# A change to a kernel

A Trainium2 kernel in raw Bass. Each change is traced through the code before it is run; then its result is given, and at the end why.

## The inputs

From the reference program:

~~~python
kernel_name = 'mk_adj_preln_d2_adj_512_d3a94c'
~~~

The reference program's inputs, by name, type and shape:

~~~text
x: float32 [128, 128, 512]
adj: bool [128, 128, 128]
L0_gnn_map_w: float32 [512, 512]
L0_gnn_map_b: float32 [512]
L0_gnn_q_w: float32 [512, 512]
L0_gnn_q_b: float32 [512]
L0_gnn_k_w: float32 [512, 512]
L0_gnn_k_b: float32 [512]
L0_gnn_gcn_map_w: float32 [512, 512]
L0_gnn_gcn_map_b: float32 [512]
L0_gnn_gcn_W: float32 [64, 64]
L1_gnn_Wq: float32 [512, 256]
L1_gnn_Wk: float32 [512, 256]
L1_gnn_Wv: float32 [512, 256]
L1_gnn_Wo: float32 [256, 512]
L1_gnn_bo: float32 [512]
~~~

## The kernel

This version passes the check below. Parts that the changes do not touch are left out, as marked.

~~~python
from contextlib import ExitStack
import numpy as np
import concourse.bass as bass
from concourse import mybir
from concourse.alu_op_type import AluOpType as ALU
ACT = mybir.ActivationFunctionType
AX_X = mybir.AxisListType.X
F32 = mybir.dt.float32
F32R = mybir.dt.float32r
BF16 = mybir.dt.bfloat16
F16 = mybir.dt.float16
I32 = mybir.dt.int32
U8 = mybir.dt.uint8
P = 128
B, D = 128, 512
KT = D // P
QUAD = 4
GROUPS = B // QUAD
DH = 64
H0, H1 = 8, 4
PAIRS0, PAIRS1 = H0 // 2, H1 // 2
INNER = H1 * DH
HB = 4
VW = DH + 2
# ... lines 25 to 28 left out
SCALE = DH ** -0.5
# ... lines 30 to 32 left out
FLOAT_MAX = 3.4028234e38
# ... lines 34 to 42 left out
def count(n):
    return BASE + n
def wait_apart(eng, sem, n, passed):
    eng.wait_ge(sem, n)
    eng.sem_inc(passed, 1)
# ... lines 48 to 66 left out
    link(tt(vh, v, minus_half, ALU.mult), plain=True)
# ... lines 68 to 77 left out
def layer_norm_factors(nc, pool, ln_chain, first, passed, st, consts):
# ... lines 79 to 82 left out
    link(tt(var, var, eps, ALU.add))
    rsqrt_steps(nc, link, rstd, var, vh, a, minus_half, three_halves)
    link(tt(nbias, mean, rstd, ALU.mult))
    link(tt(nbias, nbias, minus_one, ALU.mult))
def first_factors(nc, pool, bn_done, ln_chain, g, ln_st, consts, passed):
    pool.wait_ge(bn_done, count(2 * QUAD * (g + 1)))
# ... lines 89 to 99 stand in the diff
        ins = nc.gpsimd.memset(consts[:, n], value)
    ins.then_inc(sem, 1)
def rounds(eng, body, peeled=1):
# ... lines 103 to 106 left out
    for pair in range(pairs - peeled, pairs):
        last = pair == pairs - 1
        body(pair, 0, True, not last)
        body(pair, 1, not last, not last)
def split_products(pe, out, lhs_hi, lhs_lo, rhs_hi, rhs_lo, kts):
    last = None
# ... lines 113 to 123 left out
def layer0(nc, next_layer, next_weights, x, adj, map_w, map_wT, map_b, q_wT, q_b, k_wT, k_b, gmap_w, gmap_b, gcn_WT, x1):
    with ExitStack() as ctx:
        def sb(name, shape, dt=F32):
            return ctx.enter_context(nc.sbuf_tensor(name, shape, dt))
        def bank(name):
            return ctx.enter_context(nc.psum_tensor(name, [P, 512], F32))
        def sem(name):
            return ctx.enter_context(nc.semaphore(name))
        w_hi = {k: sb(f"w{k}_hi", [P, KT, D], F32R) for k in "qkmv"}
        w_lo = {k: sb(f"w{k}_lo", [P, KT, D], F32R) for k in "qkmv"}
        ident = next_layer["ident"]
        mb = sb("mb", [P, D])
        vb = sb("vb", [P, D])
        qb = sb("qb", [P, KT])
        kb = sb("kb", [P, KT])
# ... lines 139 to 145 stand in the diff
        gb_rows = qk[:, 5 * KT * D + P:5 * KT * D + P + KT * P].rearrange("p (k n) -> p k n", k=KT)
        hT_hi = sb("hT_hi", [P, KT, QUAD * P], F32R)
        hT_lo = sb("hT_lo", [P, KT, QUAD * P], F32R)
        xg = next_layer["xg"]
        h = sb("h", [P, 2, D])
        ln_st = next_layer["ln_st"]
        m_sb = sb("m_sb", [P, QUAD, D])
        bias_rows = m_sb[:, 0:2]
        sq = sb("sq", [P, D])
        norm_st = sb("norm_st", [P, 4, H0])
# ... lines 156 to 162 stand in the diff
        v_st = sb("v_st", [P, 4])
        v_scale = sb("v_scale", [P, 2])
# ... lines 165 to 167 left out
        mask = sb("mask", [P, 2, QUAD, P], BF16)
        bound = sb("bound", [P, 2, QUAD])
        negmax = sb("negmax", [P, 2, HB])
        zsum = sb("zsum", [P, 4, HB])
        probs = sb("probs", [P, HB, P])
        cprobs = sb("cprobs", [P, HB, P])
        cpT_hi = sb("cpT_hi", [P, HB, P], F16)
        cpT_lo = sb("cpT_lo", [P, HB, P], F16)
        epi_st = sb("epi_st", [P, 2, HB])
# ... lines 177 to 183 stand in the diff
        mapT_loaded, map_loaded, q_loaded, k_loaded, g_loaded = (sem(f"{n}_loaded") for n in ("mapT", "map", "q", "k", "g"))
        mask_loaded = [sem(f"mask_loaded{n}") for n in range(2)]
        xres_loaded = [sem(f"xres_loaded{n}") for n in range(2)]
# ... lines 187 to 200 stand in the diff
        v_bound, scale_chain, scale_done, sq_w_done = (sem(n) for n in ("v_bound", "scale_chain", "scale_done", "sq_w_done"))
        EPI_OPS = 4
        BIAS_STEPS = 1 + 2 * KT + 4
# ... lines 204 to 211 left out
        def _(sp):
# ... lines 213 to 235 left out
            def body(pair, par, proj, ahead):
# ... lines 237 to 242 left out
                for j in range(QUAD):
# ... lines 244 to 256 left out
                    wait_apart(sp, res_done, count(QUAD * t + j + 1), passed_sp)
                    sp.dma_start(x1t[t, j], o_sb[:, j % 2]).then_inc(o_stored[j % 2], 16)
            rounds(sp, body)
            for n in range(2):
                sp.wait_ge(o_stored[n], BASE + 16 * (B // 2))
        @block.gpsimd
        def _(pool):
            for s in (*pool_sems, *o_stored, next_layer["ln_chain"]):
# ... lines 265 to 271 stand in the diff
            nc.gpsimd.memset(exponent[:], EXPONENT_BITS).then_inc(s_ident, 1)
            nc.gpsimd.memset(ones_col[:], 1.0)
            small_constants(nc, consts, s_ident)
            pool.wait_ge(s_ident, 4)
            def convert_mask(pair, par):
                t = 2 * pair + par
                pool.wait_ge(mask_loaded[par], 16 * (pair + 1))
                pool.wait_ge(negmax_done, count(2 * QUAD * (t - 1)) if not isinstance(t, int) or t else BASE)
# ... lines 280 to 296 left out
            def add_residual(t, j):
                pool.wait_ge(xres_loaded[j % 2], 16 * (2 * t + j // 2 + 1))
                pool.wait_ge(epi_chain, count(EPI_OPS * (8 * t + 2 * j + 2)))
                nc.gpsimd.tensor_tensor(o_sb[:, j % 2], o_sb[:, j % 2], xres[:, j % 2], ALU.add).then_inc(res_done, 1)
            first_factors(nc, pool, bn_done, ln_chain, 0, ln_st, consts, passed_pool)
            convert_mask(0, 0)
# ... lines 303 to 310 stand in the diff
            link(nc.gpsimd.tensor_scalar(bound2, bound2, 1e-30, None, ALU.max))
            rsqrt_steps(nc, link, y, bound2, half, tmp, consts[:, 0, 0:1], consts[:, 1, 0:1])
            first_factors(nc, pool, bn_done, ln_chain, 1, ln_st, consts, passed_pool)
# ... lines 314 to 335 left out
        def _(act):
            for s in act_sems:
                act.sem_inc(s, BASE)
            def relu(g, j):
                act.wait_ge(ln_chain, count(LN_OPS * (QUAD * g + j + 1)))
                act.wait_ge(th_ready, count(QUAD * g + j - 1))
                nc.scalar.activation(h[:, j % 2], xg[:, j], ACT.Relu, bias=ln_st[:, j, 11:12],
                                     scale=ln_st[:, j, 10:11]).then_inc(relu_done, 1)
            def hT_high(g, j):
                act.wait_ge(th_ready, count(QUAD * g + j + 1))
                nc.scalar.copy(hT_hi[:, :, j * P:(j + 1) * P],
                               ps_th[:].rearrange("p (k n) -> p k n", k=KT)).then_inc(hhi_done, 1)
            def q_copy(g, par, b):
                act.wait_ge(pj_ready, count(16 * g + 2 * b + 1))
# ... lines 350 to 357 stand in the diff
                nc.scalar.activation(sq[:], m_sb[:, j], ACT.Square).then_inc(sq_done, 1)
            def nT_copy(g, j):
                act.wait_ge(tn_ready, count(QUAD * g + j + 1))
                nc.scalar.activation(nT[:, j % 2, 0], ps_tn[:].rearrange("p (k n) -> p k n", k=KT), ACT.Copy,
                                     scale=F16_SCALE).then_inc(nT_done, 1)
            def v_high(g, par, j):
                act.wait_ge(v_done, count(QUAD * g + j + 1))
                dst = v_hi[:, vslot(par, j)].rearrange("p (h c) -> p h c", h=H0)[:, :, 0:DH]
                nc.scalar.copy(dst, v32[:].rearrange("p (h c) -> p h c", h=H0)).then_inc(vhi_done, 1)
            def exps(t, u, epilogues_behind=1):
                n = 8 * t + u
                act.wait_ge(negmax_done, count(n + 1))
                act.wait_ge(cp_done, count(n))
# ... lines 371 to 377 stand in the diff
                n = 8 * t + u
                act.wait_ge(pt_ready, count(n + 1))
                act.wait_ge(av_ready, count(n))
                nc.scalar.activation(cpT_hi[:], ps_pt[:].rearrange("p (h n) -> p h n", h=HB), ACT.Copy,
                                     scale=F16_SCALE).then_inc(cph_done, 1)
            for n, kind in enumerate(["q"] * KT + ["k"] * KT + ["v"] * KT):
# ... lines 384 to 387 left out
                nc.scalar.activation(w_hi[kind][:, n % KT, :], ps_pj[n % 2][:], ACT.Copy,
                                     scale=SCALE if kind == "q" else 1.0).then_inc(prep_hi, 1)
            act.wait_ge(mapT_loaded, 16)
            nc.scalar.copy(w_hi["m"][:], raw_mapT).then_inc(prep_hi, 1)
# ... lines 392 to 398 stand in the diff
            for j in range(QUAD):
                if j < 3:
# ... lines 401 to 449 left out
        def _(dve):
            for s in (*dve_sems, next_layer["bn_done"]):
                dve.sem_inc(s, BASE)
            nc.vector.memset(gb_rows, 0.0).then_inc(prep_zero, 1)
            def stats(g, j):
                dve.wait_ge(x_loaded, 16 * (g + 1))
                row_stats(nc, dve, xg[:, j], ln_st[:, j], bn_done, count(2 * (QUAD * g + j)), passed_dve)
            def hT_low(g, j):
                dve.wait_ge(hhi_done, count(QUAD * g + j + 1))
# ... lines 459 to 468 stand in the diff
            def v_copy(g, par, j):
                dve.wait_ge(pj_ready, count(16 * g + 8 + 2 * j + 2))
                dve.wait_ge(vlo_done, count(QUAD * g + j))
                nc.vector.scalar_tensor_tensor(v32[:], ps_pj[1][:], v_scale[:, 0:1], vb[:], ALU.mult,
                                               ALU.add).then_inc(v_done, 1)
            def head_sums(g, j):
                dve.wait_ge(sq_done, count(QUAD * g + j + 1))
                nc.vector.tensor_reduce(norm_st[:, 0], sq[:].rearrange("p (h c) -> p h c", h=H0), AX_X,
                                        ALU.add).then_inc(sum_done, 1)
            def normalise(g, j):
                heads = m_sb[:, j].rearrange("p (h c) -> p h c", h=H0)
# ... lines 480 to 492 stand in the diff
                dve.wait_ge(cp_done, count(8 * t + u))
                mask_scores(nc, dve, s_ready, count(8 * t + u + 1), passed_dve, probs, ps_s, mask[:, par, u // 2],
                            negmax[:, u % 2]).then_inc(negmax_done, 1)
# ... lines 496 to 505 stand in the diff
                                               cpT_hi[:], ALU.mult, ALU.subtract).then_inc(cpl_done, 1)
            def epilogue(t, u):
                n = 8 * t + u
                j, half = u // 2, u % 2
                first = count(EPI_OPS * n)
                av = ps_av[:].rearrange("p (h n) -> p h n", h=HB)
# ... lines 512 to 533 left out
            for n, kind in enumerate(["q"] * KT + ["k"] * KT + ["v"] * KT):
# ... lines 535 to 541 left out
                if n == KT:
                    dve.wait_ge(const_loaded, 16 * 7)
                    dve.wait_ge(prep_zero, 2)
                    for b in range(KT):
                        ins = nc.vector.tensor_scalar(gb_rows[:, b], gb_rows[:, b], bcols[:, 3, b:b + 1], None, ALU.add)
                    ins.then_inc(prep_bias, 1)
                    mapped_bias(bias_rows[:, 0], raw_q, 1)
                if n == KT + 1:
                    mapped_bias(bias_rows[:, 1], raw_k, 1 + KT)
            dve.wait_ge(prep_hi, 3 * KT + 1)
            for kt in range(KT):
# ... lines 553 to 577 stand in the diff
            nc.vector.tensor_tensor(v_scale[:, 0:1].bitcast(I32), v_st[:, 1:2].bitcast(I32), exponent[:],
                                    ALU.bitwise_and).then_inc(scale_done, 1)
            dve.wait_ge(scale_done, 2)
            nc.vector.reciprocal(v_scale[:, 1:2], v_scale[:, 0:1])
            nc.vector.tensor_scalar(vb[:], vb[:], v_scale[:, 0:1], None, ALU.mult).then_inc(scale_done, 1)
            dve.wait_ge(scale_done, 3)
            for j in range(QUAD):
# ... lines 585 to 587 left out
                if j < 3:
                    head_sums(0, j)
# ... lines 590 to 610 stand in the diff
                        j = u - 2
                        dve.wait_ge(next_layer["x_loaded"][j], 16)
                        row_stats(nc, dve, xg[:, j], ln_st[:, j], next_layer["bn_done"], count(2 * j), passed_dve)
                cpT_low(t, 7)
                epilogue(t, 7)
            def body(pair, par, proj, ahead):
# ... lines 617 to 621 left out
                for u in range(8):
# ... lines 623 to 634 left out
                    if u == 0:
                        head_sums(t, 3)
# ... lines 637 to 647 stand in the diff
                        hT_low(t + 2, 3)
                    if u < 7 or proj:
# ... lines 650 to 653 left out
        def _(pe):
            for s in pe_sems:
                pe.sem_inc(s, BASE)
            def h_transpose(g, j):
                pe.wait_ge(relu_done, count(QUAD * g + j + 1))
                pe.wait_ge(hlo_done, count(QUAD * g + j))
                for kt in range(KT):
                    mm = nc.tensor.transpose(ps_th[:, kt * P:(kt + 1) * P], h[:, j % 2, kt * P:(kt + 1) * P], ident[:])
# ... lines 662 to 672 left out
            def by_node(kind, j, out):
                cols = slice(j * P, (j + 1) * P)
                split_products(nc.tensor, out, lambda k: hT_hi[:, k, cols], lambda k: hT_lo[:, k, cols],
                               lambda k: w_hi[kind][:, k, :], lambda k: w_lo[kind][:, k, :], KT).then_inc(pj_ready, 1)
            def project_q(g, b):
                if b == 0:
                    pe.wait_ge(hlo_done, count(QUAD * g + QUAD))
                    pe.wait_ge(m_done, count(QUAD * g))
                else:
                    pe.wait_ge(q_done, count(QUAD * g + b))
                by_channel("q", b, ps_pj[0][:])
            def project_k(g, b):
# ... lines 685 to 692 stand in the diff
                    pe.wait_ge(q_done, count(QUAD * g + QUAD))
                else:
                    pe.wait_ge(m_done, count(QUAD * g + j))
# ... lines 696 to 703 stand in the diff
            def scores(t, par, u):
                n = 8 * t + u
                j, half = u // 2, u % 2
# ... lines 707 to 730 stand in the diff
                pe.wait_ge(cpl_done, count(n))
                for hh in range(HB):
                    mm = nc.tensor.transpose(ps_pt[:, hh * P:(hh + 1) * P], cprobs[:, hh], ident[:])
                mm.then_inc(pt_ready, 1)
            def weigh_values(t, par, u):
                n = 8 * t + u
                j, half = u // 2, u % 2
                pe.wait_ge(cpl_done, count(n + 1))
                pe.wait_ge(epi_chain, count(EPI_OPS * n))
                pe.wait_ge(vlo_done, count(QUAD * t + j + 1))
# ... lines 741 to 747 stand in the diff
            for n in range(3 * KT):
                if n < QUAD:
# ... lines 750 to 761 left out
                rows = slice((n % KT) * P, (n % KT + 1) * P)
                if n < 2 * KT:
                    rhs = raw_q if n < KT else raw_k
                    for mk in range(KT):
                        mm = nc.tensor.matmul(out[:], raw_map[:, mk, rows], rhs[:, mk, :], start=(mk == 0), stop=(mk == KT - 1))
                else:
                    for pr in range(PAIRS0):
                        mm = nc.tensor.matmul(out[:, pr * P:(pr + 1) * P], raw_g[:, pr, rows], gw_bd, start=True, stop=True)
                mm.then_inc(prep_mm, 1)
# ... lines 771 to 780 stand in the diff
                project_q(0, b)
                project_k(0, b)
                if b == 0:
                    pe.wait_ge(sq_w_done, 1)
                    for kt in range(KT):
                        mm = nc.tensor.matmul(ps_pt[:], ones[:], w_squares[:, kt, :], start=(kt == 0), stop=(kt == KT - 1))
                    mm.then_inc(prep_mm, 1)
# ... lines 788 to 834 left out
def layer1(nc, prepared, x1, adj, bo, out):
    with ExitStack() as ctx:
        def sb(name, shape, dt=F32):
            return ctx.enter_context(nc.sbuf_tensor("l1_" + name, shape, dt))
        def bank(name):
            return ctx.enter_context(nc.psum_tensor("l1_" + name, [P, 512], F32))
        def sem(name):
            return ctx.enter_context(nc.semaphore("l1_" + name))
        widths = {"q": (KT, INNER), "k": (KT, INNER), "v": (KT, INNER), "o": (PAIRS1, D)}
        w_hi = {k: sb(f"w{k}_hi", [P, *s], F32R) for k, s in widths.items()}
        w_lo = {k: sb(f"w{k}_lo", [P, *s], F32R) for k, s in widths.items()}
        raw = {k: dst for k, (dst, _) in zip("qkvo", prepared["weights"])}
# ... lines 847 to 853 stand in the diff
        xg = prepared["xg"]
        h = sb("h", [P, 2, D])
# ... lines 856 to 858 left out
        mask = sb("mask", [P, 2, QUAD, P], BF16)
        negmax = sb("negmax", [P, 2, HB])
        zsum = sb("zsum", [P, 2, HB])
        rec = sb("rec", [P, HB])
        probs = sb("probs", [P, HB, P])
        nprobs = sb("nprobs", [P, HB, P])
        npT = sb("npT", [P, HB, P])
        aT_hi = sb("aT_hi", [P, PAIRS1, P], F32R)
# ... lines 867 to 873 stand in the diff
        x_loaded, bn_done, ln_chain = prepared["x_loaded"], prepared["bn_done"], prepared["ln_chain"]
# ... lines 875 to 887 stand in the diff
        xrt = x1.rearrange("(g j) p d -> g j p d", j=QUAD)
        adjt = adj.rearrange("(g j) p d -> g p j d", j=QUAD)
        outt = out.rearrange("(g j) p d -> g j p d", j=QUAD)
        block = ctx.enter_context(nc.Block())
        @block.sync
        def _(sp):
# ... lines 894 to 952 left out
        def _(act):
            for s in act_sems:
                act.sem_inc(s, BASE)
            def relu(g, j):
                act.wait_ge(ln_chain, count(LN_OPS * (QUAD * g + j + 1)))
                act.wait_ge(th_ready, count(QUAD * g + j - 1))
                nc.scalar.activation(h[:, j % 2], xg[:, j], ACT.Relu, bias=ln_st[:, j, 11:12],
                                     scale=ln_st[:, j, 10:11]).then_inc(relu_done, 1)
            def hT_high(g, par, j):
                act.wait_ge(th_ready, count(QUAD * g + j + 1))
                nc.scalar.copy(hT_hi[:, par, :, j * P:(j + 1) * P],
                               ps_th[:].rearrange("p (k n) -> p k n", k=KT)).then_inc(hhi_done, 1)
            def qk_copy(g, par, c):
                act.wait_ge(qk_ready, count(QUAD * g + c + 1))
# ... lines 967 to 973 stand in the diff
                act.wait_ge(np_done, count(n))
                for hh in range(HB):
                    last = nc.scalar.activation(probs[:, hh], probs[:, hh], ACT.Exp, bias=negmax[:, u % 2, hh:hh + 1], scale=-1.0,
                                                accum_out=zsum[:, u % 2, hh:hh + 1])
                last.then_inc(exp_done, 1)
# ... lines 979 to 1019 left out
        def _(dve):
            for s in dve_sems:
                dve.sem_inc(s, BASE)
            def stats(g, j):
                dve.wait_ge(x_loaded[j], 16 * (g + 1))
                row_stats(nc, dve, xg[:, j], ln_st[:, j], bn_done, count(2 * (QUAD * g + j)), passed_dve)
            def hT_low(g, par, j):
                dve.wait_ge(hhi_done, count(QUAD * g + j + 1))
# ... lines 1028 to 1036 stand in the diff
            def row_max(t, par, u):
                if u == 0:
                    dve.wait_ge(mask_ready, count(t + 1))
                dve.wait_ge(np_done, count(QUAD * t + u))
                mask_scores(nc, dve, s_ready, count(QUAD * t + u + 1), passed_dve, probs, ps_s, mask[:, par, u],
                            negmax[:, u % 2]).then_inc(negmax_done, 1)
# ... lines 1043 to 1055 left out
            def add_residual(t, u):
# ... lines 1057 to 1059 left out
                nc.vector.tensor_tensor(o_sb[:, u % 2], ps_o[:], xres[:, u % 2], ALU.add).then_inc(out_done, 1)
            for n, k in enumerate("qkvo"):
                dve.wait_ge(prep_hi, n + 1)
                nc.vector.scalar_tensor_tensor(w_lo[k][:], raw[k], SCALE if k == "q" else 1.0,
                                               w_hi[k][:].bitcast(F32), ALU.mult, ALU.subtract).then_inc(prep_lo, 1)
# ... lines 1065 to 1075 stand in the diff
                    stats(2, 0)
            row_max(0, 0, 0)
            stats(2, 1)
            normalise(0, 0)
            hT_low(2, 0, 0)
# ... lines 1081 to 1088 stand in the diff
                    if proj:
                        aT_low(t, u)
# ... lines 1091 to 1105 left out
        def _(pe):
            for s in pe_sems:
                pe.sem_inc(s, BASE)
            def h_transpose(g, j):
                pe.wait_ge(relu_done, count(QUAD * g + j + 1))
                pe.wait_ge(hlo_done, count(QUAD * g + j))
                for kt in range(KT):
                    mm = nc.tensor.transpose(ps_th[:, kt * P:(kt + 1) * P], h[:, j % 2, kt * P:(kt + 1) * P], ident[:])
                mm.then_inc(th_ready, 1)
            def project_qk(g, par, c):
# ... lines 1116 to 1123 stand in the diff
                cols = slice((c // 2) * P, (c // 2 + 1) * P)
                split_products(nc.tensor, ps_pj[0][:], lambda k: w_hi[kind][:, k, cols], lambda k: w_lo[kind][:, k, cols],
                               lambda k: hT_hi[:, par, k, :], lambda k: hT_lo[:, par, k, :], KT).then_inc(qk_ready, 1)
            def project_v(g, par, j):
                pe.wait_ge(hlo_done, count(QUAD * g + j + 1))
                pe.wait_ge(v_done, count(QUAD * g + j))
                cols = slice(j * P, (j + 1) * P)
                split_products(nc.tensor, ps_pj[1][:, 0:INNER], lambda k: hT_hi[:, par, k, cols], lambda k: hT_lo[:, par, k, cols],
                               lambda k: w_hi["v"][:, k, :], lambda k: w_lo["v"][:, k, :], KT).then_inc(vp_ready, 1)
            def scores(t, par, u):
                n = QUAD * t + u
# ... lines 1135 to 1146 stand in the diff
                pe.wait_ge(np_done, count(n + 1))
                pe.wait_ge(npT_done, count(n))
                for hh in range(HB):
                    mm = nc.tensor.transpose(ps_pt[:, hh * P:(hh + 1) * P], nprobs[:, hh], ident[:])
                mm.then_inc(pt_ready, 1)
            def weigh_values(t, par, u):
                n = QUAD * t + u
                pe.wait_ge(npT_done, count(n + 1))
                pe.wait_ge(alo_done, count(n))
                pe.wait_ge(v_done, count(n + 1))
# ... lines 1157 to 1163 stand in the diff
                pe.wait_ge(alo_done, count(n + 1))
                pe.wait_ge(out_done, count(n))
                split_products(nc.tensor, ps_o[:], lambda k: aT_hi[:, k, :], lambda k: aT_lo[:, k, :],
                               lambda k: w_hi["o"][:, k, :], lambda k: w_lo["o"][:, k, :], PAIRS1).then_inc(o_ready, 1)
            for j in range(QUAD):
                h_transpose(0, j)
            for c in range(QUAD):
                if c < 2:
                    pe.wait_ge(prep_lo, c + 1)
                project_qk(0, 0, c)
                if c == 0:
# ... lines 1175 to 1181 stand in the diff
            def body(pair, par, proj, ahead):
                t = 2 * pair + par
                for u in range(QUAD):
                    if proj:
                        project_qk(t + 1, 1 - par, u)
                    if not proj and u < QUAD - 1:
                        scores(t, par, u + 1)
# ... lines 1189 to 1194 left out
                    elif proj:
                        scores(t + 1, 1 - par, 0)
# ... lines 1197 to 1200 left out
            rounds(pe, body, peeled=2)
def build(nc, ap):
# ... lines 1203 to 1209 stand in the diff
            "weights": [(spaces[n].rearrange("p (k n) -> p k n", k=k), ctx.enter_context(nc.semaphore(f"l1_w{n}_loaded")))
                        for n, k in enumerate((KT, KT, KT, PAIRS1))],
            "ident": ctx.enter_context(nc.sbuf_tensor("ident", [P, P], F32)),
            "xg": ctx.enter_context(nc.sbuf_tensor("xg", [P, QUAD, D], F32)),
            "ln_st": ctx.enter_context(nc.sbuf_tensor("ln_st", [P, QUAD, 12], F32)),
            "x_loaded": [ctx.enter_context(nc.semaphore(f"l1_x_loaded{j}")) for j in range(QUAD)],
            "bn_done": ctx.enter_context(nc.semaphore("l1_bn_done")),
            "ln_chain": ctx.enter_context(nc.semaphore("l1_ln_chain")),
# ... lines 1218 to 1238 left out
~~~

## The check

Each version is built for the chip and then run in the instruction-level simulator with its race detector on. The run must end, and the outputs must be finite and agree with the reference within bounds. A version can fail by a data race, a semaphore race, a deadlock, NaN or inf, wrong values, a read of memory that it has not written, or a refusal by the build. The simulator fills memory that was never written with NaN and refuses most reads of bytes that still belong to an earlier tile.

## Change 1, to the kernel above

~~~diff
--- before.py
+++ after.py
@@ -89,11 +89,13 @@
     layer_norm_factors(nc, pool, ln_chain, count(LN_OPS * QUAD * g), passed, ln_st[:], consts)
     pool.wait_ge(ln_chain, count(LN_OPS * (QUAD * g + 1)))
     pool.sem_inc(ln_chain, LN_OPS * (QUAD - 1))
+def slot(hh):
+    return 2 * (hh % 2) + hh // 2
 def mask_scores(nc, dve, s_ready, n, passed, masked, scores, mask, negmax):
     wait_apart(dve, s_ready, n, passed)
-    for hh in range(HB):
-        last = nc.vector.tensor_tensor_reduce(masked[:, hh], scores[:, hh * P:(hh + 1) * P], mask, -1.0, FLOAT_MAX,
-                                              ALU.add, ALU.min, negmax[:, hh:hh + 1])
+    for i in range(HB):
+        last = nc.vector.tensor_tensor_reduce(masked[:, i], scores[:, i // 2, (i % 2) * P:(i % 2 + 1) * P], mask, -1.0,
+                                              FLOAT_MAX, ALU.add, ALU.min, negmax[:, i:i + 1])
     return last
 def small_constants(nc, consts, sem):
     for n, value in enumerate((-0.5, 1.5, LN_EPS, -1.0)):
@@ -139,7 +141,7 @@
         bcols = sb("bcols", [P, 4, KT])
         qk = next_layer["room"]
         q_sb = qk[:, 0:2 * KT * D].rearrange("p (g b n) -> p g b n", g=2, b=KT)
-        k_bd = qk[:, 2 * KT * D:].rearrange("p (g b s n) -> p g b s n", g=2, b=KT, s=2)
+        k_sb = qk[:, 2 * KT * D:4 * KT * D].rearrange("p (g b n) -> p g b n", g=2, b=KT)
         raw = [qk[:, n * KT * D:(n + 1) * KT * D].rearrange("p (k n) -> p k n", k=KT) for n in range(5)]
         raw_mapT, raw_map, raw_q, raw_k, raw_g = raw
         gw_bd = qk[:, 5 * KT * D:5 * KT * D + P]
@@ -156,7 +158,6 @@
         consts = sb("consts", [P, 4, H0])
         ones_col = sb("ones_col", [P, 1])
         nT = sb("nT", [P, 2, 2, KT, P], F16)
-        nT_bd = sb("nT_bd", [P, 2, 2, KT, 2, P], F16)
         v32 = sb("v32", [P, D])
         v_hi = sb("v_hi", [P, QUAD + 1, H0 * VW], F16)
         v_lo = sb("v_lo", [P, QUAD + 1, H0 * VW], F16)
@@ -177,7 +178,9 @@
         xres = sb("xres", [P, 2, D])
         o_sb = sb("o_sb", [P, 2, D])
         w_squares = o_sb[:].rearrange("p a n -> p (a n)").bitcast(BF16).rearrange("p (k n) -> p k n", k=KT)
-        ps_s, ps_c, ps_pt, ps_av = bank("ps_s"), bank("ps_c"), bank("ps_pt"), bank("ps_av")
+        ps_sc = ctx.enter_context(nc.psum_tensor("ps_sc", [P, 2, 512], F32))
+        ps_s, ps_c = ps_sc[:, :, 0:2 * P], ps_sc[:, :, 2 * P:]
+        ps_pt, ps_av = bank("ps_pt"), bank("ps_av")
         ps_pj = [bank("ps_pj0"), bank("ps_pj1")]
         ps_th, ps_tn = bank("ps_th"), bank("ps_tn")
         const_loaded, x_loaded = sem("const_loaded"), sem("x_loaded")
@@ -187,14 +190,14 @@
         o_stored = [sem(f"o_stored{n}") for n in range(2)]
         s_ident, prep_zero, prep_mm, prep_hi, prep_lo, prep_bias, prep_done = (
             sem(n) for n in ("s_ident", "prep_zero", "prep_mm", "prep_hi", "prep_lo", "prep_bias", "prep_done"))
-        th_ready, tn_ready, pj_ready, s_ready, c_ready, pt_ready, av_ready = pe_sems = [
-            sem(n) for n in ("th_ready", "tn_ready", "pj_ready", "s_ready", "c_ready", "pt_ready", "av_ready")]
-        relu_done, hhi_done, q_done, ka_done, sq_done, nT_done, exp_done, cph_done, vhi_done = act_sems = [
-            sem(n) for n in ("relu_done", "hhi_done", "q_done", "ka_done", "sq_done", "nT_done", "exp_done", "cph_done",
+        th_ready, tn_ready, pj_ready, s_ready, pt_ready, av_ready = pe_sems = [
+            sem(n) for n in ("th_ready", "tn_ready", "pj_ready", "s_ready", "pt_ready", "av_ready")]
+        relu_done, hhi_done, q_done, k_done, sq_done, nT_done, exp_done, cph_done, vhi_done = act_sems = [
+            sem(n) for n in ("relu_done", "hhi_done", "q_done", "k_done", "sq_done", "nT_done", "exp_done", "cph_done",
                              "vhi_done")]
-        bn_done, sum_done, n_done, epi_chain, hlo_done, kb_done, m_done, v_done, nlo_done, nbd_done, negmax_done, cp_done, cpl_done = dve_sems = [
-            sem(n) for n in ("bn_done", "sum_done", "n_done", "epi_chain", "hlo_done", "kb_done", "m_done", "v_done",
-                             "nlo_done", "nbd_done", "negmax_done", "cp_done", "cpl_done")]
+        bn_done, sum_done, n_done, epi_chain, hlo_done, m_done, v_done, nlo_done, negmax_done, cp_done, cpl_done = dve_sems = [
+            sem(n) for n in ("bn_done", "sum_done", "n_done", "epi_chain", "hlo_done", "m_done", "v_done",
+                             "nlo_done", "negmax_done", "cp_done", "cpl_done")]
         passed_dve, passed_sp, passed_pool = sem("passed_dve"), sem("passed_sp"), sem("passed_pool")
         mask_ready, res_done, ln_chain, norm_chain, vlo_done = pool_sems = [
             sem(n) for n in ("mask_ready", "res_done", "ln_chain", "norm_chain", "vlo_done")]
@@ -265,7 +268,6 @@
                 pool.sem_inc(s, BASE)
             nc.gpsimd.memset(gw_bd, 0.0).then_inc(prep_zero, 1)
             identity(nc, pool, ident[:], s_ident)
-            nc.gpsimd.memset(nT_bd[:], 0.0)
             nc.gpsimd.memset(v_hi[:], 1.0)
             nc.gpsimd.memset(v_lo[:], 0.0)
             nc.gpsimd.memset(ones[:], 1.0)
@@ -303,8 +305,6 @@
             pool.wait_ge(prep_mm, 3 * KT + 2)
             pool.wait_ge(prep_lo, 4 * KT)
             pool.wait_ge(mask_ready, count(1))
-            nc.gpsimd.memset(k_bd[DH:P, :, :, 0, :], 0.0).then_inc(prep_done, 1)
-            pool.wait_ge(prep_done, 2)
             wait_apart(pool, v_bound, 3, passed_pool)
             link = chained(pool, scale_chain, 0, SCALE_OPS, passed_pool)
             bound2, y, tmp, half = (v_st[:, n:n + 1] for n in range(4))
@@ -350,8 +350,7 @@
                 nc.scalar.activation(q_sb[:, par, b], ps_pj[0][:], ACT.Identity, bias=qb[:, b:b + 1]).then_inc(q_done, 1)
             def k_copy(g, par, b):
                 act.wait_ge(pj_ready, count(16 * g + 2 * b + 2))
-                nc.scalar.activation(k_bd[0:DH, par, b, 0], ps_pj[1][0:DH, :], ACT.Identity,
-                                     bias=kb[0:DH, b:b + 1]).then_inc(ka_done, 1)
+                nc.scalar.activation(k_sb[:, par, b], ps_pj[1][:], ACT.Identity, bias=kb[:, b:b + 1]).then_inc(k_done, 1)
             def square(g, j):
                 act.wait_ge(m_done, count(QUAD * g + j + 1))
                 act.wait_ge(sum_done, count(QUAD * g + j))
@@ -371,7 +370,8 @@
                 act.wait_ge(epi_chain, count(EPI_OPS * (n - epilogues_behind))
                             if not isinstance(n, int) or n else BASE)
                 for hh in range(HB):
-                    last = nc.scalar.activation(probs[:, hh], probs[:, hh], ACT.Exp, bias=negmax[:, u % 2, hh:hh + 1], scale=-1.0,
+                    i = slot(hh)
+                    last = nc.scalar.activation(probs[:, i], probs[:, i], ACT.Exp, bias=negmax[:, u % 2, i:i + 1], scale=-1.0,
                                                 accum_out=zsum[:, u % 4, hh:hh + 1])
                 last.then_inc(exp_done, 1)
             def cpT_high(t, u):
@@ -392,7 +392,7 @@
             act.wait_ge(prep_hi, 3 * KT)
             nc.scalar.activation(w_squares, w_hi["v"][:].bitcast(F32), ACT.Square).then_inc(sq_w_done, 1)
             act.wait_ge(prep_bias, BIAS_STEPS)
-            act.wait_ge(prep_done, 2)
+            act.wait_ge(prep_done, 1)
             for b in range(KT):
                 q_copy(0, 0, b)
                 k_copy(0, 0, b)
@@ -459,10 +459,6 @@
                 cols = slice(j * P, (j + 1) * P)
                 nc.vector.tensor_tensor(hT_lo[:, :, cols], ps_th[:].rearrange("p (k n) -> p k n", k=KT),
                                         hT_hi[:, :, cols].bitcast(F32), ALU.subtract).then_inc(hlo_done, 1)
-            def k_copy(g, par, b):
-                dve.wait_ge(pj_ready, count(16 * g + 2 * b + 2))
-                nc.vector.tensor_scalar(k_bd[DH:P, par, b, 1], ps_pj[1][DH:P, :], kb[DH:P, b:b + 1], None,
-                                        ALU.add).then_inc(kb_done, 1)
             def m_copy(g, j):
                 dve.wait_ge(pj_ready, count(16 * g + 8 + 2 * j + 1))
                 nc.vector.tensor_tensor(m_sb[:, j], ps_pj[0][:], mb[:], ALU.add).then_inc(m_done, 1)
@@ -480,13 +476,10 @@
                 dve.wait_ge(norm_chain, count(NORM_OPS * (QUAD * g + j + 1)))
                 nc.vector.tensor_tensor(heads, heads, norm_st[:, 1].unsqueeze(2).to_broadcast([P, H0, DH]),
                                         ALU.mult).then_inc(n_done, 1)
-            def nT_blocks(g, j):
+            def nT_low(g, j):
                 dve.wait_ge(nT_done, count(QUAD * g + j + 1))
                 nc.vector.scalar_tensor_tensor(nT[:, j % 2, 1], ps_tn[:].rearrange("p (k n) -> p k n", k=KT), F16_SCALE,
                                                nT[:, j % 2, 0], ALU.mult, ALU.subtract).then_inc(nlo_done, 1)
-                dve.wait_ge(nlo_done, count(QUAD * g + j + 1))
-                nc.vector.tensor_copy(nT_bd[0:DH, j % 2, :, :, 0], nT[0:DH, j % 2])
-                nc.vector.tensor_copy(nT_bd[DH:P, j % 2, :, :, 1], nT[DH:P, j % 2]).then_inc(nbd_done, 1)
             def row_max(t, par, u):
                 if u == 0:
                     dve.wait_ge(mask_ready, count(t + 1))
@@ -496,10 +489,10 @@
             def select_similar(t, par, u):
                 n, j = 8 * t + u, u // 2
                 dve.wait_ge(exp_done, count(n + 1))
-                dve.wait_ge(c_ready, count(n + 1))
                 dve.wait_ge(pt_ready, count(n))
-                nc.vector.scalar_tensor_tensor(cprobs[:], ps_c[:].rearrange("p (h n) -> p h n", h=HB),
-                                               bound[:, par, j:j + 1], probs[:], ALU.is_gt, ALU.mult).then_inc(cp_done, 1)
+                nc.vector.scalar_tensor_tensor(cprobs[:].rearrange("p (b h) n -> p b (h n)", b=2), ps_c,
+                                               bound[:, par, j:j + 1], probs[:].rearrange("p (b h) n -> p b (h n)", b=2),
+                                               ALU.is_gt, ALU.mult).then_inc(cp_done, 1)
             def cpT_low(t, u):
                 dve.wait_ge(cph_done, count(8 * t + u + 1))
                 nc.vector.scalar_tensor_tensor(cpT_lo[:], ps_pt[:].rearrange("p (h n) -> p h n", h=HB), F16_SCALE,
@@ -553,25 +546,22 @@
                 nc.vector.tensor_tensor(w_lo["m"][:, kt], raw_mapT[:, kt], w_hi["m"][:, kt].bitcast(F32),
                                         ALU.subtract).then_inc(prep_lo, 1)
             dve.wait_ge(prep_mm, 3 * KT + 2)
-            nc.vector.tensor_tensor(qb[:], ps_s[:, 0:KT], bcols[:, 1], ALU.add).then_inc(prep_bias, 1)
-            nc.vector.tensor_tensor(kb[:], ps_s[:, KT:2 * KT], bcols[:, 2], ALU.add).then_inc(prep_bias, 1)
+            nc.vector.tensor_tensor(qb[:], ps_s[:, 0, 0:KT], bcols[:, 1], ALU.add).then_inc(prep_bias, 1)
+            nc.vector.tensor_tensor(kb[:], ps_s[:, 0, KT:2 * KT], bcols[:, 2], ALU.add).then_inc(prep_bias, 1)
             dve.wait_ge(prep_bias, BIAS_STEPS - 2)
             nc.vector.tensor_scalar(qb[:], qb[:], SCALE, None, ALU.mult).then_inc(prep_bias, 1)
-            nc.vector.tensor_copy(vb[:], ps_c[:]).then_inc(prep_bias, 1)
+            nc.vector.tensor_copy(vb[:], ps_sc[:, 1]).then_inc(prep_bias, 1)
             dve.wait_ge(prep_bias, BIAS_STEPS)
             dve.wait_ge(prep_lo, 4 * KT)
-            nc.vector.memset(k_bd[0:DH, :, :, 1, :], 0.0).then_inc(prep_done, 1)
+            nc.vector.sem_inc(prep_done, 1)
             nc.vector.scalar_tensor_tensor(sq[:], vb[:], 4.0, vb[:], ALU.mult, ALU.mult).then_inc(v_bound, 1)
             dve.wait_ge(v_bound, 1)
             dve.wait_ge(prep_mm, 3 * KT + 3)
             nc.vector.scalar_tensor_tensor(sq[:], ps_pt[:], 4.0 * H_NORM2, sq[:], ALU.mult, ALU.add).then_inc(v_bound, 1)
             dve.wait_ge(v_bound, 2)
             nc.vector.tensor_reduce(v_st[:, 0:1], sq[:], AX_X, ALU.max).then_inc(v_bound, 1)
-            for b in range(KT):
-                k_copy(0, 0, b)
-                if b == 1:
-                    for j in range(QUAD):
-                        stats(1, j)
+            for j in range(QUAD):
+                stats(1, j)
             dve.wait_ge(scale_chain, SCALE_OPS)
             nc.vector.tensor_scalar(v_st[:, 1:2], v_st[:, 1:2], F16_SCALE, None, ALU.mult).then_inc(scale_done, 1)
             dve.wait_ge(scale_done, 1)
@@ -590,21 +580,21 @@
                 v_copy(0, 0, j)
                 hT_low(1, j)
                 if j == 2:
-                    nT_blocks(0, 0)
+                    nT_low(0, 0)
             row_max(0, 0, 0)
             def last_group(t, par):
                 for u in range(8):
                     select_similar(t, par, u)
                     if u > 0:
                         cpT_low(t, u - 1)
+                    if u in (1, 2, 4):
+                        nT_low(t, (1, 2, 4).index(u) + 1)
                     if u < 7:
                         row_max(t, par, u + 1)
                     if u < 2:
                         normalise(t, 2 + u)
                     if u == 0:
                         head_sums(t, 3)
-                    if u in (1, 2, 4):
-                        nT_blocks(t, (1, 2, 4).index(u) + 1)
                     if u > 0:
                         epilogue(t, u - 1)
                     if 2 <= u < 2 + QUAD:
@@ -637,11 +627,9 @@
                     if proj and u in (5, 6, 7):
                         head_sums(t + 1, u - 5)
                     if u in (1, 3, 5):
-                        nT_blocks(t, (u + 1) // 2)
+                        nT_low(t, (u + 1) // 2)
                     if proj and u == 7:
-                        nT_blocks(t + 1, 0)
-                    if proj and u < KT:
-                        k_copy(t + 1, 1 - par, u)
+                        nT_low(t + 1, 0)
                     if proj and u >= 4:
                         v_copy(t + 1, 1 - par, u - 4)
                     if ahead and u == 7:
@@ -685,8 +673,7 @@
                 if b == 0:
                     pe.wait_ge(v_done, count(QUAD * g))
                 else:
-                    pe.wait_ge(ka_done, count(QUAD * g + b))
-                    pe.wait_ge(kb_done, count(QUAD * g + b))
+                    pe.wait_ge(k_done, count(QUAD * g + b))
                 by_channel("k", b, ps_pj[1][:])
             def project_m(g, j):
                 if j == 0:
@@ -696,8 +683,7 @@
                 by_node("m", j, ps_pj[0][:])
             def project_v(g, j):
                 if j == 0:
-                    pe.wait_ge(ka_done, count(QUAD * g + QUAD))
-                    pe.wait_ge(kb_done, count(QUAD * g + QUAD))
+                    pe.wait_ge(k_done, count(QUAD * g + QUAD))
                 else:
                     pe.wait_ge(v_done, count(QUAD * g + j))
                 by_node("v", j, ps_pj[1][:])
@@ -707,24 +693,25 @@
                 cols = slice(j * P, (j + 1) * P)
                 if u == 0:
                     pe.wait_ge(q_done, count(QUAD * t + QUAD))
-                    pe.wait_ge(ka_done, count(QUAD * t + QUAD))
-                    pe.wait_ge(kb_done, count(QUAD * t + QUAD))
+                    pe.wait_ge(k_done, count(QUAD * t + QUAD))
+                if half == 0:
+                    pe.wait_ge(nlo_done, count(QUAD * t + j + 1))
                 pe.wait_ge(negmax_done, count(n))
+                pe.wait_ge(cp_done, count(n))
                 for pl in range(2):
                     pr = 2 * half + pl
-                    mm = nc.tensor.matmul(ps_s[:, 2 * pl * P:2 * (pl + 1) * P].rearrange("p (h n) -> p h n", h=2), q_sb[:, par, pr, cols], k_bd[:, par, pr, :, cols],
-                                          start=True, stop=True)
-                mm.then_inc(s_ready, 1)
-                pe.wait_ge(cp_done, count(n))
-                if half == 0:
-                    pe.wait_ge(nbd_done, count(QUAD * t + j + 1))
+                    for b in range(2):
+                        rows = slice(DH * b, DH * b + DH)
+                        nc.tensor.matmul(ps_s[:, b, pl * P:(pl + 1) * P], q_sb[rows, par, pr, cols], k_sb[rows, par, pr, cols],
+                                         start=True, stop=True)
                 for pl in range(2):
                     pr = 2 * half + pl
                     for n, (x_part, y_part) in enumerate(((0, 0), (0, 1), (1, 0))):
-                        mm = nc.tensor.matmul(ps_c[:, 2 * pl * P:2 * (pl + 1) * P].rearrange("p (h n) -> p h n", h=2),
-                                              nT[:, j % 2, x_part, pr, :], nT_bd[:, j % 2, y_part, pr],
-                                              start=(n == 0), stop=(n == 2))
-                mm.then_inc(c_ready, 1)
+                        for b in range(2):
+                            rows = slice(DH * b, DH * b + DH)
+                            mm = nc.tensor.matmul(ps_c[:, b, pl * P:(pl + 1) * P], nT[rows, j % 2, x_part, pr, :],
+                                                  nT[rows, j % 2, y_part, pr, :], start=(n == 0), stop=(n == 2))
+                mm.then_inc(s_ready, 1)
             def prob_transpose(t, u):
                 n = 8 * t + u
                 pe.wait_ge(cp_done, count(n + 1))
@@ -741,7 +728,7 @@
                 for hh in range(HB):
                     hd = HB * half + hh
                     for n, (probs_part, v_part) in enumerate(((cpT_hi, v_hi), (cpT_hi, v_lo), (cpT_lo, v_hi))):
-                        mm = nc.tensor.matmul(ps_av[:, hh * P:hh * P + VW], probs_part[:, hh],
+                        mm = nc.tensor.matmul(ps_av[:, hh * P:hh * P + VW], probs_part[:, slot(hh)],
                                               v_part[:, vslot(par, j), hd * VW:(hd + 1) * VW], start=(n == 0), stop=(n == 2))
                 mm.then_inc(av_ready, 1)
             pe.wait_ge(s_ident, 4)
@@ -771,10 +758,10 @@
             pe.wait_ge(prep_bias, 1 + 2 * KT)
             for n in range(2 * KT):
                 cols = slice((n % KT) * P, (n % KT + 1) * P)
-                mm = nc.tensor.matmul(ps_s[:, n:n + 1], bias_rows[:, n // KT, cols], ones_col[:], start=True, stop=True)
+                mm = nc.tensor.matmul(ps_s[:, 0, n:n + 1], bias_rows[:, n // KT, cols], ones_col[:], start=True, stop=True)
             mm.then_inc(prep_mm, 1)
             for pr in range(PAIRS0):
-                mm = nc.tensor.matmul(ps_c[:, pr * P:(pr + 1) * P], gb_rows[:, pr, :], gw_bd, start=True, stop=True)
+                mm = nc.tensor.matmul(ps_sc[:, 1, pr * P:(pr + 1) * P], gb_rows[:, pr, :], gw_bd, start=True, stop=True)
             mm.then_inc(prep_mm, 1)
             pe.wait_ge(prep_lo, 3 * KT)
             for b in range(KT):
@@ -847,7 +834,7 @@
         ident = prepared["ident"]
         bo_rows = sb("bo_rows", [P, D])
         q_sb = sb("q_sb", [P, 2, PAIRS1, QUAD * P])
-        k_bd = sb("k_bd", [P, 2, PAIRS1, 2, QUAD * P])
+        k_sb = sb("k_sb", [P, 2, PAIRS1, QUAD * P])
         v_sb = sb("v_sb", [P, 2, QUAD, INNER])
         hT_hi = sb("hT_hi", [P, 2, KT, QUAD * P], F32R)
         hT_lo = sb("hT_lo", [P, 2, KT, QUAD * P], F32R)
@@ -867,7 +854,8 @@
         aT_lo = sb("aT_lo", [P, PAIRS1, P], F32R)
         xres = sb("xres", [P, 2, D])
         o_sb = sb("o_sb", [P, 2, D])
-        ps_s, ps_pt, ps_av, ps_o, ps_th = bank("ps_s"), bank("ps_pt"), bank("ps_av"), bank("ps_o"), bank("ps_th")
+        ps_s = ctx.enter_context(nc.psum_tensor("l1_ps_s", [P, 2, 512], F32))
+        ps_pt, ps_av, ps_o, ps_th = bank("ps_pt"), bank("ps_av"), bank("ps_o"), bank("ps_th")
         ps_pj = [bank("ps_pj0"), bank("ps_pj1")]
         raw_loaded = {k: loaded for k, (_, loaded) in zip("qkvo", prepared["weights"])}
         bo_loaded = sem("bo_loaded")
@@ -875,13 +863,13 @@
         mask_loaded = [sem(f"mask_loaded{n}") for n in range(2)]
         xres_loaded = [sem(f"xres_loaded{n}") for n in range(2)]
         o_stored = [sem(f"o_stored{n}") for n in range(2)]
-        s_consts, prep_hi, prep_lo, prep_zero = sem("s_consts"), sem("prep_hi"), sem("prep_lo"), sem("prep_zero")
+        s_consts, prep_hi, prep_lo = sem("s_consts"), sem("prep_hi"), sem("prep_lo")
         th_ready, qk_ready, vp_ready, s_ready, pt_ready, av_ready, o_ready = pe_sems = [
             sem(n) for n in ("th_ready", "qk_ready", "vp_ready", "s_ready", "pt_ready", "av_ready", "o_ready")]
-        relu_done, hhi_done, q_done, ka_done, exp_done, npT_done, ahi_done = act_sems = [
-            sem(n) for n in ("relu_done", "hhi_done", "q_done", "ka_done", "exp_done", "npT_done", "ahi_done")]
-        hlo_done, kb_done, v_done, negmax_done, rec_done, np_done, alo_done, out_done = dve_sems = [
-            sem(n) for n in ("hlo_done", "kb_done", "v_done", "negmax_done", "rec_done", "np_done", "alo_done", "out_done")]
+        relu_done, hhi_done, q_done, k_done, exp_done, npT_done, ahi_done = act_sems = [
+            sem(n) for n in ("relu_done", "hhi_done", "q_done", "k_done", "exp_done", "npT_done", "ahi_done")]
+        hlo_done, v_done, negmax_done, rec_done, np_done, alo_done, out_done = dve_sems = [
+            sem(n) for n in ("hlo_done", "v_done", "negmax_done", "rec_done", "np_done", "alo_done", "out_done")]
         passed_dve, passed_sp, passed_pool = sem("passed_dve"), sem("passed_sp"), sem("passed_pool")
         mask_ready, res_ready = pool_sems = [sem("mask_ready"), sem("res_ready")]
         xt = x1.rearrange("(g j) p d -> g j p d", j=QUAD)
@@ -967,7 +955,7 @@
                 if c % 2 == 0:
                     nc.scalar.copy(q_sb[:, par, c // 2], ps_pj[0][:]).then_inc(q_done, 1)
                 else:
-                    nc.scalar.copy(k_bd[0:DH, par, c // 2, 0], ps_pj[0][0:DH, :]).then_inc(ka_done, 1)
+                    nc.scalar.copy(k_sb[:, par, c // 2], ps_pj[0][:]).then_inc(k_done, 1)
             def exps(t, u):
                 n = QUAD * t + u
                 act.wait_ge(negmax_done, count(n + 1))
@@ -1028,9 +1016,6 @@
                 cols = slice(j * P, (j + 1) * P)
                 nc.vector.tensor_tensor(hT_lo[:, par, :, cols], ps_th[:].rearrange("p (k n) -> p k n", k=KT),
                                         hT_hi[:, par, :, cols].bitcast(F32), ALU.subtract).then_inc(hlo_done, 1)
-            def k_copy(g, par, c):
-                dve.wait_ge(qk_ready, count(QUAD * g + c + 1))
-                nc.vector.tensor_copy(k_bd[DH:P, par, c // 2, 1], ps_pj[0][DH:P, :]).then_inc(kb_done, 1)
             def v_copy(g, par, j):
                 dve.wait_ge(vp_ready, count(QUAD * g + j + 1))
                 nc.vector.tensor_copy(v_sb[:, par, j], ps_pj[1][:, 0:INNER]).then_inc(v_done, 1)
@@ -1065,11 +1050,7 @@
                 hT_low(0, 0, n)
             for j in range(QUAD):
                 stats(1, j)
-            nc.vector.memset(k_bd[0:DH, :, :, 1], 0.0)
-            nc.vector.memset(k_bd[DH:P, :, :, 0], 0.0).then_inc(prep_zero, 2)
             for j in range(QUAD):
-                if j % 2:
-                    k_copy(0, 0, j)
                 v_copy(0, 0, j)
                 hT_low(1, 1, j)
                 if j == 2:
@@ -1081,8 +1062,6 @@
             def body(pair, par, proj, ahead):
                 t = 2 * pair + par
                 for u in range(QUAD):
-                    if proj and u % 2:
-                        k_copy(t + 1, 1 - par, u)
                     if proj:
                         v_copy(t + 1, 1 - par, u)
                     following = (t + (u + 1) // QUAD, (u + 1) % QUAD)
@@ -1116,8 +1095,7 @@
                 if c == 0:
                     pe.wait_ge(hlo_done, count(QUAD * g + QUAD))
                 if c % 2 == 0:
-                    pe.wait_ge(ka_done, count(2 * g + c // 2))
-                    pe.wait_ge(kb_done, count(2 * g + c // 2))
+                    pe.wait_ge(k_done, count(2 * g + c // 2))
                 else:
                     pe.wait_ge(q_done, count(2 * g + c // 2 + 1))
                 kind = "qk"[c % 2]
@@ -1135,12 +1113,13 @@
                 cols = slice(u * P, (u + 1) * P)
                 if u == 0:
                     pe.wait_ge(q_done, count(2 * t + 2))
-                    pe.wait_ge(ka_done, count(2 * t + 2))
-                    pe.wait_ge(kb_done, count(2 * t + 2))
+                    pe.wait_ge(k_done, count(2 * t + 2))
                 pe.wait_ge(negmax_done, count(n))
                 for pr in range(PAIRS1):
-                    mm = nc.tensor.matmul(ps_s[:, 2 * pr * P:2 * (pr + 1) * P].rearrange("p (h n) -> p h n", h=2), q_sb[:, par, pr, cols], k_bd[:, par, pr, :, cols],
-                                          start=True, stop=True)
+                    for b in range(2):
+                        rows = slice(DH * b, DH * b + DH)
+                        mm = nc.tensor.matmul(ps_s[:, b, pr * P:(pr + 1) * P], q_sb[rows, par, pr, cols], k_sb[rows, par, pr, cols],
+                                              start=True, stop=True)
                 mm.then_inc(s_ready, 1)
             def prob_transpose(t, u):
                 n = QUAD * t + u
@@ -1157,7 +1136,7 @@
                 for hh in range(HB):
                     rows = slice(DH * (hh % 2), DH * (hh % 2) + DH)
                     mm = nc.tensor.matmul(ps_av[rows, (hh // 2) * P:(hh // 2 + 1) * P],
-                                          v_sb[:, par, u, hh * DH:(hh + 1) * DH], npT[:, hh], start=True, stop=True)
+                                          v_sb[:, par, u, hh * DH:(hh + 1) * DH], npT[:, slot(hh)], start=True, stop=True)
                 mm.then_inc(av_ready, 1)
             def project_out(t, u):
                 n = QUAD * t + u
@@ -1175,7 +1154,6 @@
                     pe.wait_ge(prep_lo, 3)
                 project_v(0, 0, c)
                 h_transpose(1, c)
-            pe.wait_ge(prep_zero, 2)
             scores(0, 0, 0)
             h_transpose(2, 0)
             pe.wait_ge(prep_lo, 4)
@@ -1203,7 +1181,7 @@
     x1 = nc.dram_tensor("x1_scratch", (B, P, D), F32, kind="Internal").ap()
     with ExitStack() as ctx:
         room = ctx.enter_context(nc.sbuf_tensor("room", [P, 2 * KT * D + 2 * KT * 2 * D], F32))
-        keys = 2 * KT * D
+        keys = 4 * KT * D
         spaces = [room[:, keys + n * KT * INNER:keys + (n + 1) * KT * INNER] for n in range(4)]
         prepared = {
             "room": room,
~~~

### Trace

1. Hunks in order.
- `slot(hh)` is added; `mask_scores` reads scores as `[bank, column]`.
- Layer 0: `k_bd` becomes `k_sb` at room columns 2·KT·D to 4·KT·D; `nT_bd` goes.
- `ps_s` and `ps_c` become halves of `ps_sc` [P, 2, 512].
- `c_ready`, `ka_done`, `kb_done`, `nbd_done` go; `k_done` comes.
- Pool loses two memsets; `prep_done` drops from 2 to 1.
- ACT copies all of K; `exps` uses `slot`.
- DVE loses `k_copy`; `nT_blocks` becomes `nT_low`, moved earlier in `last_group`; `select_similar` loses a wait.
- PE scores become 64-row matmuls, with one `s_ready` after both products; AV uses `slot(hh)`.
- Bias matmuls go to `ps_sc`.
- Layer 1: same treatment, `prep_zero` gone, `keys` = 4·KT·D.

2. PSUM space. Layer 0: `ps_sc` takes 4 KiB, two banks, plus pt, av, pj0, pj1, th, tn, making 8. Layer 1: 2 + pt, av, o, th + pj0, pj1, again 8. Both exactly fill PSUM. `ps_sc[:, b]` is 2 KiB, and as the first allocation each b is one bank.

3. Do two row tiles hit one bank? Rows 0–63 (b=0) write `ps_s[:, 0, ...]` and `ps_c[:, 0, ...]`; rows 64–127 write index 1. The PSUM page of the Trainium skill forbids different row tiles in one bank at once; here each tile has its own. The operands start at partition 0 or 64 on both sides, which are legal row positions, and each output is 128 columns inside one bank. This holds in layer 1 too.

4. Do start flags destroy an open group? Bank 0 sees s pl0, s pl1, c pl0 n=0,1,2, then c pl1 n=0,1,2. `start=True` of c pl1 clears the bank's bits, but c pl0 has finished and data is kept. The inner b loop interleaves groups only across different banks. No open sum is lost.

5. Engine collisions on the shared banks. Before any write, `scores` waits `negmax_done, count(n)` and `cp_done, count(n)`. For n=1 both row_max(0) and select(0) have completed. DVE reads only after `s_ready, n+1`, which the last c matmul raises; matmuls complete in order, so all b=0 writes are covered. `select_similar` without `c_ready` is covered by row_max having waited for that same `s_ready`. ACT never reads `ps_sc` in the printed lines. Prep reads of `ps_sc` end by `prep_bias` BIAS_STEPS, which ACT awaits before q_done, and scores(0) awaits q_done.

6. Head order. The matmul for pair pl, half b writes bank b, column block pl, so i = 2b + pl. The head is hh = 2pl + b, and slot(hh) = 2b + pl: 0→0, 1→2, 2→1, 3→3. `mask_scores` reads bank i//2, block i%2, matching. Layer 0 `exps` uses i for probs and negmax, and hh for zsum; the AV product uses `probs_part[:, slot(hh)]` with v of hd. `select_similar` pairs ps_c [P,2,256] with probs regrouped "(b h) n", the same order and shape.

7. Layer 1 leaves `exps` at hh everywhere: is zsum then permuted against its consumer? probs, negmax and zsum are all in slot order. The multiply into nprobs is left out, but its names (`rec`, `nprobs`) point to normalising before the transpose, slot by slot, and only `npT[:, slot(hh)]` maps back. Consistent as far as printed.

8. Room overlap. Size 4096 + 8192 = 12288 floats. q_sb 0–4096, k_sb 4096–8192. Layer 1 weights start at 8192, 4 × 1024, ending at 12288 exactly. They overlap raw_g, gw_bd and gb_rows, used only in preparation. The load's wait is left out; formerly those spaces lay over k_bd's group 0, live into the last pair, so it had to be late.

9. q_copy and k_copy overwrite raw_mapT and raw_q. ACT now waits `prep_done, 1`. DVE issues `sem_inc(prep_done, 1)` after waiting prep_mm 3·KT+2, prep_bias BIAS_STEPS and prep_lo 4·KT, so raw readers are finished. It is a sequencer increment, but those waits are on completions. Pool's old increment and wait left together.

10. Counts. `k_done` rises 4 per group in layer 0: project_k b=1 waits 4g+1, project_v j=0 waits 4g+4, scores u=0 waits 4t+4. In layer 1 it rises 2 per group (c=1, 3): c=0 waits 2g, c=2 waits 2g+1, scores 2t+2. All met. The single reader of ps_pj K data is now ACT. Bytes of k_sb are all written before being read, so the zero memsets and `prep_zero` are not needed.

11. Does the stricter `s_ready` deadlock? For half 0, scores now waits nlo_done(4t+j+1) before `s_ready`, so nT_low(j) must precede row_max(2j) on DVE. Start: nT_low(0,0) precedes row_max(0,0,0). Body: u=1,3,5 gives j=1,2,3, and u=7 gives (t+1,0), all above the closing `if u < 7 or proj:`, whose body is left out. In last_group nT_low 1, 2, 3 at u=1, 2, 4 now precede row_max 2, 3, 5; scores 2, 4, 6 need them. Satisfied on DVE.

12. Moving nT_low(2) before row_max(3) makes it fatal if ACT issues nT_copy(2) after exps(3), since exps(3) waits row_max(3). ACT's order is left out. With the default `epilogues_behind=1`, exps(3) waits epilogue(1), which already came after nT_blocks(2) on DVE, so the passing order had nT_copy(2) first. The same holds for exps(2)/copy 1 and exps(5)/copy 3. A call with 2 would leave this open. On PE, the old scores(4) and scores(6) needed those transposes already, and the old DVE placed nT_blocks before select(3) and select(5).

13. cp_done before s: select(u) precedes row_max(u+1) in both loops, so scores(u+1) is released in time. DVE's stats(1, j), now earlier, still wait x_loaded 32. The old k_copy(0,0) needed all hT_low(0, j) earlier on DVE, so relu(0, j) can finish and the load can issue.

14. nT slot reuse: nT_copy(j) waits tn_ready, raised on PE after scores of j−2, which already read nT. nlo_done on PE implies nT_done, since DVE waited for it. `n` is shadowed only after the waits using it.

15. Weighing: no printed line fails. The riskiest new access is the PE write of ps_s into a bank whose ps_c half DVE reads, closed by `pe.wait_ge(cp_done, count(n))` placed before it. What remains is ACT's left-out order in the last group and possible leftover names in left-out lines. The forecast is a pass.

Verdict before the run: it passes the check (chance of passing: 83 in 100).

### Result

The version passed the check. It also gave the right result on a Trainium2 chip.

## Why change 1 passed

A near version failed with a data race:

~~~text
PsumBankConflict: PSUM bank conflict (core 0): DVE READ(ps_sc) and the earlier PE WRITE(ps_sc) both use PSUM bank 0, partitions 0-31, and nothing orders them: the earlier instruction is PE instruction #307 and engine DVE is only synchronized with PE instructions through #296.
Prior Instruction I-4764 :  PE Matmult out=[dt.float32@ps_sc_set+384:[[1024, 128], [1, 128]]] in=[dt.float16@nT_set+128:[[2048, 64], [1, 128]], dt.float16@nT_set+640:[[2048, 64], [1, 128]]] start_tensor_calc=False stop_tensor_calc=True tile_size=(64, 128) tile_position=(0, 0) 
[cut]
~~~

From that version to this one (the hunks that bear on the fault; 2 others are left out):

~~~diff
--- before.py
+++ after.py
@@ -490,5 +490,4 @@
                 n, j = 8 * t + u, u // 2
                 dve.wait_ge(exp_done, count(n + 1))
-                dve.wait_ge(c_ready, count(n + 1))
                 dve.wait_ge(pt_ready, count(n))
                 nc.vector.scalar_tensor_tensor(cprobs[:].rearrange("p (b h) n -> p b (h n)", b=2), ps_c,
@@ -589,4 +588,6 @@
                     if u > 0:
                         cpT_low(t, u - 1)
+                    if u in (1, 2, 4):
+                        nT_low(t, (1, 2, 4).index(u) + 1)
                     if u < 7:
                         row_max(t, par, u + 1)
@@ -595,6 +596,4 @@
                     if u == 0:
                         head_sums(t, 3)
-                    if u in (1, 2, 4):
-                        nT_low(t, (1, 2, 4).index(u) + 1)
                     if u > 0:
                         epilogue(t, u - 1)
@@ -696,15 +695,14 @@
                     pe.wait_ge(q_done, count(QUAD * t + QUAD))
                     pe.wait_ge(k_done, count(QUAD * t + QUAD))
+                if half == 0:
+                    pe.wait_ge(nlo_done, count(QUAD * t + j + 1))
                 pe.wait_ge(negmax_done, count(n))
+                pe.wait_ge(cp_done, count(n))
                 for pl in range(2):
                     pr = 2 * half + pl
                     for b in range(2):
                         rows = slice(DH * b, DH * b + DH)
-                        mm = nc.tensor.matmul(ps_s[:, b, pl * P:(pl + 1) * P], q_sb[rows, par, pr, cols], k_sb[rows, par, pr, cols],
-                                              start=True, stop=True)
-                mm.then_inc(s_ready, 1)
-                if half == 0:
-                    pe.wait_ge(nlo_done, count(QUAD * t + j + 1))
-                wait_apart(pe, cp_done, count(n), passed_pe)
+                        nc.tensor.matmul(ps_s[:, b, pl * P:(pl + 1) * P], q_sb[rows, par, pr, cols], k_sb[rows, par, pr, cols],
+                                         start=True, stop=True)
                 for pl in range(2):
                     pr = 2 * half + pl
@@ -714,5 +712,5 @@
                             mm = nc.tensor.matmul(ps_c[:, b, pl * P:(pl + 1) * P], nT[rows, j % 2, x_part, pr, :],
                                                   nT[rows, j % 2, y_part, pr, :], start=(n == 0), stop=(n == 2))
-                mm.then_inc(c_ready, 1)
+                mm.then_inc(s_ready, 1)
             def prob_transpose(t, u):
                 n = 8 * t + u
~~~

The riskiest part is that `ps_s` and `ps_c` now share both banks of `ps_sc`. A DVE read of one half must therefore never overlap a PE write of the other.

Two orders keep this right. Before any write, PE waits `pe.wait_ge(negmax_done, count(n))` and `pe.wait_ge(cp_done, count(n))`, so DVE's earlier reads are over. `mm.then_inc(s_ready, 1)` then sits on the last `ps_c` matmul, so `mask_scores` starts only after both products.

The near version raised `s_ready` after the `ps_s` matmuls, then issued the `ps_c` ones. Its message names a PE write at `ps_sc_set+384` with nT inputs, tile position (0, 0) and start False. That is the last product of pl = 1, b = 0, since 256 + 128 = 384. DVE was synchronized only through PE #296, and this write is #307. The reading instruction is not printed, but it is the row maximum of the same scores: `select_similar` still waited for `c_ready` there, which follows the last `ps_c` write.

The rule comes from the message and the PSUM page: two engines on one bank and quadrant need an order, even at different columns. Because `s_ready` now also waits on `nlo_done`, `nT_low(t, 1)` had to precede `row_max(t, par, 2)` in the last group.

The trace in hindsight. The forecast was right. Step 5 decided it, by checking both orders on the shared banks, although it never names the early `s_ready` as the danger. Step 11 closed, on DVE, the deadlock risk that the later `s_ready` brings; step 12 left ACT's order in the last group open for a call with 2. Step 7 guessed the `nprobs` multiply from names; steps 8, 12 and 14 leaned on the left-out load wait, ACT order and PE transpose order. The pass settles these for the check: the zsum order, the room overlap, the last group's order and leftover names. The chip's right result is separate evidence for that run.

To carry over. When two PSUM products are packed into the same banks, check that the semaphore releasing the reader of one is raised after the last write of the other, or that the writer waits for that read before it writes the other, and that every wait this puts before the semaphore can still be met in the program order of each engine it depends on, not the reader engine's alone.
